# A change to a kernel

A Trainium2 kernel in raw Bass. Each change is traced through the code before it is run; then its result is given, and at the end why.

## The inputs

From the reference program:

~~~python
kernel_name = 'mk_decoder_postln_d1_seqx_r8_f287f1'
~~~

The reference program's inputs, by name, type and shape:

~~~text
x: float32 [32, 64, 128]
ctx_1024: float32 [32, 64, 128]
L0_attn_wq_sem: float32 [128, 64]
L0_attn_wk_sem: float32 [128, 64]
L0_attn_wq_geo: float32 [128, 64]
L0_attn_wk_geo: float32 [128, 64]
L0_attn_wv: float32 [128, 128]
L0_attn_wo: float32 [128, 128]
L0_attn_k_sem_null: float32 [64]
L0_attn_k_geo_null: float32 [64]
L0_attn_v_null: float32 [128]
L0_xattn_Wq: float32 [128, 128]
L0_xattn_bq: float32 [128]
L0_xattn_Wk: float32 [128, 128]
L0_xattn_bk: float32 [128]
L0_xattn_Wv: float32 [128, 128]
L0_xattn_bv: float32 [128]
L0_xattn_Wo: float32 [128, 128]
L0_xattn_bo: float32 [128]
L0_ffn_W1: float32 [8, 128, 512]
L0_ffn_b1: float32 [8, 512]
L0_ffn_W2: float32 [8, 512, 128]
L0_ffn_b2: float32 [8, 128]
L0_ffn_Wr: float32 [128, 8]
L0_ffn_br: float32 [8]
~~~

## The kernel

This version passes the check below. Parts that the changes do not touch are left out, as marked.

~~~python
from contextlib import ExitStack
import numpy as np
import concourse.bass as bass
from concourse import mybir
ALU = mybir.AluOpType
ACT = mybir.ActivationFunctionType
AX = mybir.AxisListType
F32 = mybir.dt.float32
BF16 = mybir.dt.bfloat16
I32 = mybir.dt.int32
U32 = mybir.dt.uint32
P = 128
B, T, D = 32, 64, 128
H, HD = 16, 8
E, F = 8, 512
NT = B * T // P
BPT = P // T
EPS = 1e-5
STRIPS, HPS = 4, 4
FC = F // P
SLOTS = (NT * P + E * (P - 1)) // P
REGION = NT * P + P
ROW = D + 2
NO_TOKEN = 1 << 20
SCALE = 0.5
# ... lines 26 to 33 stand in the diff
for _n, _w in CONSTS:
    COL[_n] = (_at, _at + _w)
    _at += _w
NCONST = _at
FIRST_CONSTS = COL["chan8"][0]
class Tile:
    def __init__(self, c, i=None, U=1):
        self.c, self.i, self.U = c, i, U
        self.n = c if i is None else i * U + c
    def __add__(self, k):
        return Tile(self.c + k, self.i, self.U)
    def ring(self, size):
        return self.c % size
    def turn(self, size):
        return self.c // size if self.i is None else self.i * (self.U // size) + self.c // size
def run_steps(eng, step, total, U, tail):
    looped = (total - tail) // U
    with eng.Fori(0, looped) as i:
        for c in range(U):
            step(Tile(c, i, U), False)
    for n in range(looped * U, total):
        step(Tile(n), True)
def decoder_layer(nc, a, out):
    with ExitStack() as ctx:
        def sb(name, shape, dt=F32):
            return ctx.enter_context(nc.sbuf_tensor(name, shape, dt))
        def sem(name):
            return ctx.enter_context(nc.semaphore(name))
# ... lines 62 to 72 stand in the diff
        x_all, ctxT = sb("x_all", [P, NT, D]), sb("ctxT", [P, B * T])
        pad_row = sb("pad_row", [P, ROW])
        token_ids = sb("token_ids", [P, NT], I32)
        def const(name, parts=P):
            lo, hi = COL[name]
# ... lines 78 to 93 stand in the diff
        stats2 = sb("stats2", [P, NT, 6])
        var_eps, rstd = sb("var_eps", [P, 2, NT]), sb("rstd", [P, 2, NT])
        sumT, sqk = sb("sumT", [P, 2, B]), sb("sqk", [P, 3, B])
# ... lines 97 to 114 left out
        gxT, hid, gel, gelT = sb("gxT", [P, 2, P]), sb("hid", [P, 2, F]), sb("gel", [P, 2, F]), sb("gelT", [P, 2, F])
        z, z_stats, z_mv, z_rstd = sb("z", [P, 2, D]), sb("z_stats", [P, 2, 6]), sb("z_mv", [P, 2, 2]), sb("z_rstd", [P, 2, 2])
        z_out = sb("z_out", [P, RING, D])
# ... lines 118 to 126 stand in the diff
            eps2_ready rstd2_ready x2_ready x2T_done x2T_ready logits_done lg_ready lmax_ready ld_ready lex_ready
            lsum_ready gate_ready eq_ready eqr_ready first_ready onehot_ready ranks_done counts_done slot1 slot2
            slot3 slots_ready cnt_ready row_at_ready empties_in route scattered scattered_last ef_ready e_ready
# ... lines 130 to 134 left out
        def count_first(eng, *values):
            values = [v if isinstance(v, int) else eng.to_reg(v) for v in values]
            eng.wait_ge(S["consts_in"], 16)
            return values if len(values) > 1 else values[0]
# ... lines 139 to 146 left out
        def circulants(engine, g):
            shape = [P, 4, 16, 8]
            engine.tensor_tensor(circ[:, 4 * g:4 * g + 4, :].rearrange("p t (a r) -> p t a r", r=8),
                                 const("band").rearrange("p (a r) -> p a r", r=8).unsqueeze(1).to_broadcast(shape),
                                 w_perm[:, :].rearrange("p (t r) -> p t r", r=8)[:, 4 * g:4 * g + 4, :].unsqueeze(2).to_broadcast(shape),
                                 ALU.mult).then_inc(S["circ_ready" if g == 0 else "circ_rest_ready"], 1)
        def add_empties(eng, experts_here):
            eng.wait_ge(S["cnt_ready"], 1)
# ... lines 155 to 169 stand in the diff
        def _(sp):
            def load_x(t):
                if t.i is not None or t.c >= 4:
                    sp.wait_ge(S["v_done"], t.n - 3)
                sp.dma_start(xT[:, t.ring(4), :], a["xT"][:, bass.ds(t.n * P, P)]).then_inc(x_in[t.ring(4)], 16)
            sp.dma_start(wqk[:, :], a["wqk"]).then_inc(S["wqk_in"], 16)
            load_x(Tile(0))
            sp.dma_start(consts[:, 0:FIRST_CONSTS], a["consts"][:, 0:FIRST_CONSTS]).then_inc(S["consts_in"], 16)
# ... lines 178 to 184 stand in the diff
            sp.dma_start(xattn_w[:, :, :], a["xattn_w"]).then_inc(S["weights_in"], 16)
            sp.dma_start(bo_bc[:, :], a["bo"].partition_broadcast(P)).then_inc(S["weights_in"], 16)
            sp.dma_start(ctxT[:, :], a["ctxT"]).then_inc(S["ctxT_in"], 16)
            sp.dma_start(x_all[:, :, :], a["x"].rearrange("(t p) d -> p t d", p=P)).then_inc(S["x_all_in"], 16)
            sp.dma_start(consts[:, FIRST_CONSTS:], a["consts"][:, FIRST_CONSTS:]).then_inc(S["late_consts_in"], 16)
            sp.dma_start(wr[:, :], a["wr"]).then_inc(S["router_in"], 16)
            sp.dma_start(br_bc[:, :], a["br"].partition_broadcast(P)).then_inc(S["router_in"], 16)
            sp.dma_start(token_ids[:, :], a["token_ids"]).then_inc(S["ids_in"], 16)
            sp.dma_start(pad_row[:, :], a["pad_row"].partition_broadcast(P)).then_inc(S["pad_row_in"], 16)
            sp.wait_ge(S["pad_row_in"], 16)
            sp.dma_start(rows_dram[E * REGION:, :], pad_row[:, :]).then_inc(S["empties_in"], 16)
# ... lines 196 to 198 left out
            sp.dma_start(w1[:, :], a["w1"]).then_inc(S["ffn_in"], 16)
            sp.dma_start(w2[:, :], a["w2"]).then_inc(S["ffn_in"], 16)
            sp.dma_start(b1_bc[:, :], a["b1"].partition_broadcast(P)).then_inc(S["ffn_in"], 16)
            sp.dma_start(b2_bc[:, :], a["b2"].partition_broadcast(P)).then_inc(S["ffn_in"], 16)
            def load_rows(t, static, row=None):
                r = t.ring(RING)
                row = sp.value_load(row_at[0:1, bass.ds(t.n, 1)], min_val=0, max_val=E * REGION) if row is None else row
                if not static or t.c >= RING:
                    sp.wait_ge(S["token_taken"], t.n - (RING - 1))
                sp.dma_start(g_rows[:, r, :], rows_dram[bass.ds(row, P), :]).then_inc(gathered[r], 16)
            add_empties(sp, range(E // 2))
            sp.wait_ge(S["row_at_ready"], 1)
            first_rows = [sp.value_load(row_at[0:1, n:n + 1], min_val=0, max_val=E * REGION) for n in range(RING)]
            sp.wait_ge(S["empties_in"], 16 * (E + 1))
            sp.wait_ge(S["scattered"], 16 * (NT - 4))
            sp.wait_ge(S["scattered_last"], 16 * 4)
# ... lines 215 to 217 left out
            with sp.Fori(0, n0) as i:
                for c in range(RING, 2 * RING):
                    load_rows(Tile(c, i, RING), False)
            for n in range(RING + RING * n0, SLOTS):
                load_rows(Tile(n), True)
# ... lines 223 to 268 stand in the diff
            for g in range(GROUPS):
                inverse_std(0, mv, g, "agg_ready", "eps_ready", "rstd_ready")
            pool.wait_ge(S["wperm_ready"], 1)
            circulants(nc.gpsimd, 1)
            pool.wait_ge(S["wperm_ready"], 2)
            circulants(nc.gpsimd, 2)
            circulants(nc.gpsimd, 3)
            for g in range(GROUPS - 1):
                inverse_std(1, mv2, g, "agg2_ready", "eps2_ready", "rstd2_ready")
            for g in range(GROUPS):
                if g == 1:
                    inverse_std(1, mv2, GROUPS - 1, "agg2_ready", "eps2_ready", "rstd2_ready")
                pool.wait_ge(S["slots_ready"], g + 1)
                pool.wait_ge(S["gate_ready"], g + 1)
                for t in range(4 * g, 4 * g + 4):
                    pool.indirect_dma_start(out=rows_dram, out_offset=bass.IndirectOffsetOnAxis(ap=slots[:, t:t + 1], axis=0),
                                            in_=rows[:, t, :], in_offset=None, bounds_check=E * REGION - 1,
                                            oob_is_err=False).then_inc(S["scattered" if g < GROUPS - 1 else "scattered_last"], 16)
            def deviation(t):
                r = t.ring(2)
                turn = count_first(pool, t.n + 1)
                pool.wait_ge(S["z_agg"], turn)
                nc.gpsimd.tensor_scalar(z_rstd[:, r, 0:1], z_mv[:, r, 1:2], EPS, None, ALU.add).then_inc(S["z_eps"], 1)
                pool.wait_ge(S["z_eps"], t.n + 1)
                nc.gpsimd.tensor_tensor(z_rstd[:, r, 1:2], z_rstd[:, r, 0:1], const("minus_half")[:, 0:1], ALU.pow).then_inc(S["z_rs"], 1)
            def store(t):
                q = t.ring(RING)
                turn = count_first(pool, t.n + 1)
                pool.wait_ge(S["z_ready"], turn)
# ... lines 298 to 304 left out
            run_steps(pool, finish_tile, SLOTS - 1, RING, 0)
            store(Tile(SLOTS - 1))
            for r in range(RING):
                pool.wait_ge(stored[r], 16 * ((SLOTS - 1 - r) // RING + 1))
        @block.tensor
# ... lines 310 to 317 stand in the diff
                pe.wait_ge(S["rope_done"], t.n + 1)
                if t.i is not None or t.c >= 1:
                    pe.wait_ge(S["v_ready"], t.n)
                nc.tensor.transpose(qkT_ps[:, 0:128], roped[:, r, 0:128], ident)
                nc.tensor.transpose(qkT_ps[:, 128:256], roped[:, r, 128:256], ident)
                for b in range(BPT):
                    for half in range(2):
# ... lines 325 to 376 stand in the diff
                nc.tensor.matmul(ps[:, 6, 0:128], xattn_w[:, 2, :], xattn_w[:, 3, :], start=True, stop=True)
                pe.wait_ge(S["bv_ready"], 1)
                nc.tensor.matmul(ps[:, 6, 128:256], bv_bc[:, :], xattn_w[:, 3, :], start=True, stop=True).then_inc(S["bvo_done"], 1)
            def context(g):
                bank = 6 if g == 1 else 4 + g
                if g == 0:
                    pe.wait_ge(S["ctxT_in"], 16)
                    pe.wait_ge(S["wvo_ready"], 1)
                    pe.wait_ge(S["bvo_ready"], 1)
                nc.tensor.matmul(ps[:, bank, :], ident, bvo[:, :].unsqueeze(1).to_broadcast([P, 4, P]), start=True, stop=False, skip_group_check=True)
                for c in range(4):
                    t = 4 * g + c
                    last = nc.tensor.matmul(ps[:, bank, c * P:(c + 1) * P], ctxT[:, t * P:(t + 1) * P], wvo[:, :],
                                            start=False, stop=True, skip_group_check=True)
                last.then_inc(S["cw_done"], 1)
# ... lines 392 to 394 left out
            pe.wait_ge(S["attn_in"], 16 * 4)
            turn_qk(Tile(0))
# ... lines 397 to 426 stand in the diff
                attn_step(Tile(n), True)
                if n == 0:
                    context(1)
                    pe.wait_ge(S["cw_ready"], 2)
            with pe.Fori(0, (NT - 8) // 4) as i:
                for c in range(4, 8):
                    attn_step(Tile(c, i, 4), False)
            for n in range(NT - 4, NT):
                attn_step(Tile(n), True)
            def sums(g):
                for t in range(4 * g, 4 * g + 4):
                    pe.wait_ge(S["x1_ready"], t + 1)
                    last = nc.tensor.matmul(ps[:, 0, BPT * t:BPT * (t + 1)], y_all[:, t, :], const("batch_ind"), start=True, stop=True)
                last.then_inc(S["sums_ready"], 1)
# ... lines 441 to 452 stand in the diff
            nc.tensor.matmul(ps[:, 2, 0:B], xattn_w[:, 1, :], sumT[:, 0, :], start=True, stop=True)
            nc.tensor.matmul(ps[:, 2, B:2 * B], xattn_w[:, 0, :], sumT[:, 1, :], start=True, stop=True).then_inc(S["sqk_done"], 1)
            pe.wait_ge(S["prod_ready"], 1)
            nc.tensor.matmul(ps[0:B, 3, 0:8], sqk[:, 2, :], const("chan8"), start=True, stop=True).then_inc(S["mean_done"], 1)
            pe.wait_ge(S["wt_ready"], 1)
            nc.tensor.matmul(ps[:, 3, 128:256], const("batch_rows", B), w_tiles[:, :], start=True, stop=True).then_inc(S["wtok_done"], 1)
            context(2)
            for g in range(GROUPS):
# ... lines 461 to 467 left out
                for c in range(4):
                    t = 4 * g + c
                    last = nc.tensor.matmul(ps[:, 4 + g, c * P:(c + 1) * P], circ[:, t, :], cw[:, t, :], start=True, stop=True)
                last.then_inc(S["mix_done"], 1)
            def turn_x2(g):
                for c in range(4):
                    pe.wait_ge(S["x2_ready"], 4 * g + c + 1)
                    last = nc.tensor.transpose(ps[:, 4 + g, c * P:(c + 1) * P], rows[:, 4 * g + c, 0:D], ident)
                last.then_inc(S["x2T_done"], 1)
            def router(g):
                pe.wait_ge(S["x2T_ready"], g + 1)
                for c in range(4):
                    last = nc.tensor.matmul(ps[:, g, c * E:(c + 1) * E], x2T[:, 4 * g + c, :], wr[:, :], start=True, stop=True)
                last.then_inc(S["logits_done"], 1)
            def ranks(g):
# ... lines 483 to 485 left out
                last = nc.tensor.matmul(ranks_ps, tri_b, oh, start=True, stop=False, skip_group_check=True)
                for s in range(1, 4):
                    last = nc.tensor.matmul(ranks_ps[:, E * s:], ones_b, oh[:, 0:E * (4 - s)], start=False, stop=True, skip_group_check=True)
                for t in range(4 * g):
                    last = nc.tensor.matmul(ranks_ps, ones_b, onehot[:, t:t + 1, :].to_broadcast([P, 4, E]),
                                            start=False, stop=True, skip_group_check=True)
                last.then_inc(S["ranks_done"], 1)
# ... lines 493 to 504 left out
            for t in range(NT):
                last = nc.tensor.matmul(ps[:, 0, 0:E], ones_b, onehot[:, t, :], start=(t == 0), stop=(t == NT - 1))
# ... lines 507 to 523 left out
            def turn_hidden(t):
                r = t.ring(2)
                pe.wait_ge(S["gel_ready"], t.n + 1)
                for c in range(FC):
                    last = nc.tensor.transpose(ps[:, 2 + r, c * P:(c + 1) * P], gel[:, r, c * P:(c + 1) * P], ident)
                last.then_inc(S["gelT_done"], 1)
            def down(t, static):
# ... lines 531 to 535 left out
                for c in range(FC):
                    last = nc.tensor.matmul(y_ps(r), gelT[:, r, c * P:(c + 1) * P], w2[:, bass.ds(e * (FC * D) + c * D, D)],
                                            start=(c == 0), stop=(c == FC - 1))
                last.then_inc(S["down_done"], 1)
# ... lines 540 to 567 left out
        def _(act):
            def copy(o, i):
# ... lines 570 to 579 stand in the diff
            def take_qv(t):
                r = t.ring(2)
                act.wait_ge(S["v_done"], t.n + 1)
                copy(qkT[:, r, :], qkT_ps).then_inc(S["qkT_ready"], 1)
                for half in range(2):
                    rows_h = slice(64 * half, 64 * half + 64)
                    dst = v_blocks[rows_h, t.ring(4), :].rearrange("p (g w) -> p g w", w=PAIR)
                    src = v_ps[rows_h, :].rearrange("p (g w) -> p g w", w=2 * HD)
                    last = copy(dst[:, :, half * (HD + 1):half * (HD + 1) + HD], src[:, :, half * HD:half * HD + HD])
                last.then_inc(S["v_ready"], 1)
            def exponent(t, half):
                cols_h = slice(512 * half, 512 * half + 512 + H * half)
                act.wait_ge(used[half], t.n + 1)
                nc.scalar.activation(probs[:, t.ring(2), cols_h], probs[:, t.ring(2), cols_h], ACT.Exp, scale=SCALE).then_inc(exped[half], 1)
            act.wait_ge(S["blocks_zero"], 1)
            def take_group(target, g, bank, done, ready):
                act.wait_ge(S[done], g + 1)
                copy(target[:, 4 * g:4 * g + 4, :].rearrange("p a b -> p (a b)"), ps[:, bank, :]).then_inc(S[ready], 1)
# ... lines 598 to 603 left out
            def attn_step(t, static):
                if not static or t.c >= 2:
                    take_attnT(t + -2)
                take_probsT(t, 0)
                if not static or t.c + 1 < NT:
                    exponent(t + 1, 0)
                take_probsT(t, 1)
                if not static or t.c + 3 < NT:
                    take_qv(t + 3)
                if not static or t.c + 1 < NT:
                    exponent(t + 1, 1)
# ... lines 615 to 645 left out
            def take_rows(t):
                act.wait_ge(S["gxT_done"], t.n + 1)
                copy(gxT[:, t.ring(2), :], ps[:, 4 + t.ring(2), 0:P]).then_inc(S["gxT_ready"], 1)
# ... lines 649 to 652 left out
            def take_hidden(t):
                r = t.ring(2)
                act.wait_ge(S["gelT_done"], t.n + 1)
                copy(gelT[:, r, :], ps[:, 2 + r, :]).then_inc(S["gelT_ready"], 1)
# ... lines 657 to 668 left out
        def _(dve):
# ... lines 670 to 675 left out
            def rope(t):
                r = t.ring(2)
                dve.wait_ge(S["proj_done"], t.n + 1)
                main = proj_ps[:, 0:256].rearrange("p (h c) -> p h c", c=HD)
                ra = roped[:, r, :].rearrange("p (h c) -> p h c", c=HD)
                rb = rope_b[:, r, :].rearrange("p (h c) -> p h c", c=4)
                v.tensor_tensor(ra, main, const("cos8").unsqueeze(1).to_broadcast([P, 2 * H, HD]), ALU.mult)
                for a in (0, 2):
# ... lines 684 to 709 stand in the diff
                                rden[:, r, :].unsqueeze(2).to_broadcast([P, H, HD]), ALU.mult).then_inc(S["attn_ready"], 1)
            def residual(t):
                y = y_all[:, bass.ds(t.n, 1), :].squeeze(1)
                dve.wait_ge(S["wo_done"], t.n + 1)
                v.tensor_tensor(y, wo_ps, x_all[:, bass.ds(t.n, 1), :].squeeze(1), ALU.add).then_inc(S["wo_used"], 1)
            def statistics(t):
                turn = count_first(dve, t.n + 1)
                dve.wait_ge(S["wo_used"], turn)
                v.bn_stats(stats[:, bass.ds(t.n, 1), :].squeeze(1), y_all[:, bass.ds(t.n, 1), :].squeeze(1)).then_inc(S["y_all_ready"], 1)
            v.memset(v_blocks[:, :, :], 0.0).then_inc(S["blocks_clear"], 1)
            dve.wait_ge(S["blocks_clear"], 1)
            for half in range(2):
                ones_at = v_blocks[64 * half:64 * half + 64, :, :].rearrange("p r (g w) -> p (r g) w", w=PAIR)[:, :, half * (HD + 1) + HD]
                last = v.memset(ones_at, 1.0)
            last.then_inc(S["blocks_zero"], 1)
# ... lines 725 to 753 stand in the diff
            v.tensor_copy(tri_b, const("earlier"))
# ... lines 755 to 772 stand in the diff
                for c in range(4, 8):
                    attn_step(Tile(c, i, 4), False)
# ... lines 775 to 778 left out
            def normalized(k, mean_var, source, target, t, done):
                v.tensor_scalar(target, source[:, t, :], mean_var[:, t, 0:1], rstd[:, k, t:t + 1],
                                ALU.subtract, ALU.mult).then_inc(S[done], 1)
            def first_norm(g):
                dve.wait_ge(S["rstd_ready"], g + 1)
                for t in range(4 * g, 4 * g + 4):
                    normalized(0, mv, y_all, y_all[:, t, :], t, "x1_ready")
            for n in range(NT - 4, NT):
                attn_step(Tile(n), True)
                if n < NT - 1:
# ... lines 789 to 796 stand in the diff
                statistics(Tile(n))
            aggregate(stats, mv, GROUPS - 1, "y_all_ready", "agg_ready")
            first_norm(GROUPS - 1)
            dve.wait_ge(S["sums_ready"], GROUPS)
            v.tensor_copy(sumT[:, 1, :], ps[:, 0, 0:B]).then_inc(S["sumT_ready"], 1)
            v.tensor_scalar(cols[:, 1:3], cols[:, 1:3], float(T), None, ALU.mult).then_inc(S["sk_ready"], 1)
            dve.wait_ge(S["sqk_done"], 1)
            dve.wait_ge(S["sk_ready"], 1)
            v.tensor_scalar(sqk[:, 0, :], ps[:, 2, 0:B], cols[:, 2:3], 1.0 / (H * T), ALU.add, ALU.mult).then_inc(S["sq_ready"], 1)
            dve.wait_ge(S["sq_ready"], 1)
            v.scalar_tensor_tensor(sqk[:, 2, :], ps[:, 2, B:2 * B], cols[:, 1:2], sqk[:, 0, :], ALU.add, ALU.mult).then_inc(S["prod_ready"], 1)
            dve.wait_ge(S["mean_done"], 1)
            mean = ps[0:B, 3, 0:8]
            v.tensor_reduce(wcol[:, 0:1], mean, AX.X, ALU.max).then_inc(S["m_max"], 1)
            dve.wait_ge(S["m_max"], 1)
            v.tensor_scalar(wsm[:, 0, :], mean, wcol[:, 0:1], None, ALU.subtract).then_inc(S["m_sub"], 1)
            dve.wait_ge(S["m_exp"], 1)
            v.tensor_reduce(wcol[:, 1:2], wsm[:, 1, :], AX.X, ALU.add).then_inc(S["m_sum"], 1)
# ... lines 815 to 817 left out
            v.tensor_scalar(wsm[:, 2, :], wsm[:, 1, :], wcol[:, 2:3], None, ALU.mult).then_inc(S["w_ready"], 1)
            dve.wait_ge(S["w_ready"], 1)
            v.tensor_tensor(w_tiles[:, :].rearrange("p (t c) -> p t c", c=8), const("batch_tile", B).rearrange("p (t c) -> p t c", c=8),
                            wsm[:, 2, :].unsqueeze(1).to_broadcast([B, NT, 8]), ALU.mult).then_inc(S["wt_ready"], 1)
# ... lines 822 to 824 left out
            def permute(half):
# ... lines 826 to 828 left out
                v.tensor_tensor(taps, w_tok[:, :].rearrange("p (t c) -> p t c", c=8)[:, tiles, :].unsqueeze(2).to_broadcast([P, n, 8, 8]),
                                const("tap_of").rearrange("p (r c) -> p r c", c=8).unsqueeze(1).to_broadcast([P, n, 8, 8]),
                                ALU.mult).then_inc(S["wtaps"], 1)
                dve.wait_ge(S["wtaps"], half + 1)
                v.tensor_reduce(w_perm[:, :].rearrange("p (t r) -> p t r", r=8)[:, tiles, :], taps, AX.X, ALU.add).then_inc(S["wperm_ready"], 1)
# ... lines 834 to 955 left out
            def z_statistics(t, static):
                r = t.ring(2)
                turn = count_first(dve, t.n + 1)
# ... lines 959 to 962 left out
                turn = count_first(dve, t.n + 1)
                dve.wait_ge(S["z_st"], turn)
# ... lines 965 to 984 left out
def shape_constants():
# ... lines 986 to 997 left out
    c["batch_tile"] = (p[:, None] // BPT == p[None] // 8)
    c["tap_of"] = ((p[:, None, None] - np.arange(8)[None, :, None]) % 8 == np.arange(8)[None, None]).reshape(P, 64)
    c["band"] = (p[:, None] // T == p[None] // T) & ((p[:, None] - p[None]) % T < 8)
    c["batch_ind"] = (p[:, None] // T == np.arange(BPT)[None])
    c["rev8"] = np.broadcast_to(8 - np.arange(8)[None], (P, 8))
    c["thresholds"] = np.broadcast_to(P * np.arange(16)[None], (P, 16))
# ... lines 1004 to 1010 stand in the diff
    c["earlier"] = p[:, None] < p[None]
    f32 = np.concatenate([c[n].astype(np.float32) for n, _ in CONSTS], 1)
    ids = (P * np.arange(NT)[None] + p[:, None]).astype(np.int32)
    pad = np.zeros(ROW, np.int32)
    pad[D + 1] = NO_TOKEN
    return f32, ids, pad.view(np.float32)
def kernel(**inputs):
# ... lines 1018 to 1021 left out
    L = "L0_attn_"
    def headed(geo, sem):
        return np.concatenate([geo.reshape(-1, H, 4), sem.reshape(-1, H, 4)], 2).reshape(-1, P)
# ... lines 1025 to 1027 left out
    knull = headed(g[L + "k_geo_null"][None], g[L + "k_sem_null"][None])[0]
    arrays = {
        "consts": f32, "token_ids": ids, "pad_row": pad,
        "x": x, "xT": x.T, "ctxT": g["ctx_1024"].reshape(B * T, D).T,
        "wqk": np.concatenate([headed(g[L + "wq_geo"], g[L + "wq_sem"]), headed(g[L + "wk_geo"], g[L + "wk_sem"])], 1),
# ... lines 1033 to 1047 left out
~~~

## The check

Each version is built for the chip and then run in the instruction-level simulator with its race detector on. The run must end, and the outputs must be finite and agree with the reference within bounds. A version can fail by a data race, a semaphore race, a deadlock, NaN or inf, wrong values, a read of memory that it has not written, or a refusal by the build. The simulator fills memory that was never written with NaN and refuses most reads of bytes that still belong to an earlier tile.

## Change 1, to the kernel above

~~~diff
--- before.py
+++ after.py
@@ -26,8 +26,9 @@
 RING = 6
 GROUPS = NT // 4
 PAIR = 2 * (HD + 1)
+KW = T + 1
 CONSTS = [("ident", 128), ("cos8", 8), ("sin4", 4), ("strip", 4), ("strip_head", 4), ("head16", 16), ("causal", T),
-          ("same_pos", T), ("chan8", 8), ("batch_rows", 128), ("batch_tile", 128), ("tap_of", 64),
+          ("chan8", 8), ("batch_rows", 128), ("batch_tile", 128), ("tap_of", 64),
           ("band", 128), ("batch_ind", 2), ("rev8", 8), ("thresholds", 16), ("upto8", 64), ("region_at", E), ("slot_row", SLOTS),
           ("slot_j", SLOTS), ("minus_half", 16), ("earlier", P)]
 COL, _at = {}, 0
@@ -62,11 +63,11 @@
         rows_dram = nc.dram_tensor("token_rows", (E * REGION + P, ROW), F32, kind="Internal").ap()
         ps = ctx.enter_context(nc.psum_tensor("ps", [P, 8, 512], F32))
         consts = sb("consts", [P, NCONST])
-        cb = sb("cb", [P, 2 * P], BF16)
+        cb = sb("cb", [P, 3 * P + KW], BF16)
         wqk, wv, wo = sb("wqk", [P, 256]), sb("wv", [P, P]), sb("wo", [P, P])
         xattn_w = sb("xattn_w", [P, 4, P])
         cols = sb("cols", [P, 4])
-        vnull_bc, bo_bc = sb("vnull_bc", [16, P]), sb("bo_bc", [P, P])
+        vnull_bc, bo_bc = sb("vnull_bc", [P, P]), sb("bo_bc", [P, P])
         wr, br_bc = sb("wr", [P, E]), sb("br_bc", [P, E])
         w1, w2 = sb("w1", [P, E * F]), sb("w2", [P, E * FC * D])
         b1_bc, b2_bc = sb("b1_bc", [P, E * F]), sb("b2_bc", [P, E * D])
@@ -78,16 +79,17 @@
             return consts[0:parts, lo:hi]
         ident = const("ident")
         tri_b, ones_b = cb[:, 0:P], cb[:, P:2 * P]
-        knull, vnull = sb("knull", [P, H]), sb("vnull", [H, H * (HD + 1)])
+        ident_b, causal_b = cb[:, 2 * P:3 * P], cb[:, 3 * P:3 * P + KW]
+        vnull = sb("vnull", [P, H * (HD + 1)])
         bv_bc, wvo, bvo = sb("bv_bc", [P, P]), sb("wvo", [P, P]), sb("bvo", [P, P])
         xT = sb("xT", [P, 4, P])
         roped, rope_b = sb("roped", [P, 2, 256]), sb("rope_b", [P, 2, 128])
-        qkT, q_strips, k4 = sb("qkT", [P, 2, 2 * P]), sb("q_strips", [P, 2, STRIPS, P]), sb("k4", [P, 2, 2, BPT, HPS, T])
+        qkT, k4 = sb("qkT", [P, 2, 2 * P]), sb("k4", [P, 2, BPT, HPS, KW])
         v_blocks = sb("v_blocks", [P, 4, BPT * 8 * PAIR])
-        null_s = sb("null_s", [P, 2, H])
-        row_max, row_max2 = sb("row_max", [P, 2, H]), sb("row_max2", [P, 2, H])
+        row_max = sb("row_max", [P, 2, H])
         probs = sb("probs", [P, 2, H * T + H])
-        probsT, nullT = sb("probsT", [P, 2, 8, P]), sb("nullT", [16, 2, P])
+        probsT = sb("probsT", [P, 2, 8, P])
+        null_v, weighed = sb("null_v", [P, 2, H * (HD + 1)]), sb("weighed", [P, 2, H * (HD + 1)])
         rden, attn, attnT = sb("rden", [P, 2, H]), sb("attn", [P, 2, P]), sb("attnT", [P, 2, P])
         y_all, y2_all = sb("y_all", [P, NT, D]), sb("y2_all", [P, NT, D])
         stats, mv, mv2 = sb("stats", [P, NT, 6]), sb("mv", [P, NT, 2]), sb("mv2", [P, NT, 2])
@@ -118,9 +120,8 @@
         S = {name: sem(name) for name in """
             wqk_in consts_in late_consts_in router_in weights_in attn_in x_in0 x_in1 x_in2 x_in3 x_all_in ctxT_in
             ffn_in ids_in pad_row_in mask_ready blocks_clear blocks_zero knull_ready vnull_ready bv_ready
-            wvo_ready bvo_done bvo_ready proj_done rope_b_done rope_done v_done qkT_ready null_taken k4_ready
-            v_ready null_done exp0 exp1 scored0 scored1 used0 used1 max_a0 max_a1 max0 max1 probsT_done0
-            probsT_done1 probsT_ready attn_done attn_r attn_ready attnT_done attnT_ready wo_done wo_used
+            wvo_ready bvo_done bvo_ready proj_done rope_b_done rope_done v_done qkT_ready k4_ready
+            v_ready exp0 exp1 scored used0 used1 max_ready probsT_done probsT_ready null_v_ready attn_done attn_w attn_r attn_ready attnT_done attnT_ready wo_done wo_used
             y_all_ready agg_ready eps_ready rstd_ready x1_ready sums_ready sumT_ready sqk_done sk_ready sq_ready
             prod_ready mean_done m_max m_sub m_exp m_sum m_rec w_ready wt_ready wtok_done wtok_ready wtaps
             wperm_ready cw_done cw_ready circ_ready circ_rest_ready mix_done y2_ready y2_stats agg2_ready
@@ -155,15 +156,13 @@
             for e in experts_here:
                 count = eng.value_load(cnt_i[0:1, e:e + 1], min_val=0, max_val=NT * P)
                 eng.dma_start(rows_dram[bass.ds(count + e * REGION, P), :], pad_row[:, :]).then_inc(S["empties_in"], 16)
-        scored, used, max_a, maxed, exped = ([S[f"{k}{half}"] for half in range(2)] for k in ("scored", "used", "max_a", "max", "exp"))
-        probsT_done = [S["probsT_done0"], S["probsT_done1"]]
+        used, exped = ([S[f"{k}{half}"] for half in range(2)] for k in ("used", "exp"))
         gathered = [S[f"gathered{r}"] for r in range(RING)]
         stored = [S[f"out_st{r}"] for r in range(RING)]
-        scores_ps = [ps[:, half, :].rearrange("p (h k) -> p h k", k=T) for half in range(2)]
-        nullT_ps, wo_ps = ps[0:16, 2, 0:P], ps[:, 2, 128:256]
-        probsT_ps = [ps[:, 4 + half, :] for half in range(2)]
+        strips_ps = ps[:, 0:STRIPS, 0:HPS * KW].rearrange("p s (h k) -> p s h k", k=KW)
+        probsT_ps = ps[:, 4, :]
+        proj_ps, wo_ps = ps[:, 5, 0:256], ps[:, 5, 256:384]
         attn_ps, attnT_ps = ps[:, 6, 0:H * (HD + 1)], ps[:, 6, 256:384]
-        proj_ps, null_ps = ps[:, 3, 0:256], ps[:, 3, 256:256 + H]
         qkT_ps, v_ps = ps[:, 7, 0:256], ps[:, 7, 256:512]
         block = ctx.enter_context(nc.Block())
         @block.sync
@@ -178,7 +177,7 @@
             sp.dma_start(wv[:, :], a["wv"]).then_inc(S["attn_in"], 16)
             load_x(Tile(1))
             sp.dma_start(cols[:, :], a["cols"]).then_inc(S["attn_in"], 16)
-            sp.dma_start(vnull_bc[:, :], a["v_null"].partition_broadcast(16)).then_inc(S["attn_in"], 16)
+            sp.dma_start(vnull_bc[:, :], a["v_null"].partition_broadcast(P)).then_inc(S["attn_in"], 16)
             load_x(Tile(2))
             sp.dma_start(wo[:, :], a["wo"]).then_inc(S["attn_in"], 16)
             load_x(Tile(3))
@@ -223,46 +222,56 @@
         @block.gpsimd
         def _(pool):
             def rope_add(t):
-                turn, blocks = count_first(pool, t.n + 1, t.n * 4)
+                turn, blocks = count_first(pool, t.n + 1, t.n)
                 pool.wait_ge(S["rope_b_done"], turn)
                 if t.i is not None or t.c >= 2:
                     pool.wait_ge(S["k4_ready"], blocks)
                 r = t.ring(2)
                 ra = roped[:, r, :].rearrange("p (h c) -> p h c", c=HD)[:, :, 0:4]
                 nc.gpsimd.tensor_tensor(ra, ra, rope_b[:, r, :].rearrange("p (h c) -> p h c", c=4), ALU.add).then_inc(S["rope_done"], 1)
-            def qk_blocks(t):
+            def k_blocks(t):
                 turn = count_first(pool, t.n + 1)
                 pool.wait_ge(S["qkT_ready"], turn)
-                pool.wait_ge(S["rope_done"], 2 if t.i is None and t.c == 0 else turn)
-                r = t.ring(2)
-                for half in range(2):
-                    rows_h = slice(64 * half, 64 * half + 64)
-                    strips = slice(2 * half, 2 * half + 2)
-                    nc.gpsimd.tensor_tensor(q_strips[rows_h, r, strips, :], qkT[rows_h, r, 0:P].unsqueeze(1).to_broadcast([64, 2, P]),
-                                            const("strip")[rows_h, strips].unsqueeze(2).to_broadcast([64, 2, P]), ALU.mult).then_inc(S["k4_ready"], 1)
-                    src = qkT[rows_h, r, P:2 * P].rearrange("p (b k) -> p b k", b=BPT).unsqueeze(2).to_broadcast([64, BPT, HPS, T])
-                    m = const("strip_head")[rows_h, :].unsqueeze(1).unsqueeze(3).to_broadcast([64, BPT, HPS, T])
-                    nc.gpsimd.tensor_tensor(k4[rows_h, r, half, :, :, :], src, m, ALU.mult).then_inc(S["k4_ready"], 1)
+                r = t.ring(2)
+                src = qkT[:, r, P:2 * P].rearrange("p (b k) -> p b k", b=BPT).unsqueeze(2).to_broadcast([P, BPT, HPS, T])
+                m = const("strip_head").unsqueeze(1).unsqueeze(3).to_broadcast([P, BPT, HPS, T])
+                nc.gpsimd.tensor_tensor(k4[:, r, :, :, 0:T], src, m, ALU.mult).then_inc(S["k4_ready"], 1)
+            def null_values(t):
+                turn, before = count_first(pool, t.n + 1, t.n - 1 if t.i is not None or t.c >= 2 else 0)
+                pool.wait_ge(exped[1], turn)
+                if t.i is not None or t.c >= 2:
+                    pool.wait_ge(S["attn_w"], before)
+                r = t.ring(2)
+                weights = probs[:, r, H * T:H * T + H].unsqueeze(2).to_broadcast([P, H, HD + 1])
+                nc.gpsimd.tensor_tensor(null_v[:, r, :].rearrange("p (h w) -> p h w", w=HD + 1), weights,
+                                        vnull[:, :].rearrange("p (h w) -> p h w", w=HD + 1), ALU.mult).then_inc(S["null_v_ready"], 1)
             rope_add(Tile(0))
             rope_add(Tile(1))
-            pool.wait_ge(S["mask_ready"], 1)
-            qk_blocks(Tile(0))
-            qk_blocks(Tile(1))
+            k_blocks(Tile(0))
+            k_blocks(Tile(1))
             rope_add(Tile(2))
-            qk_blocks(Tile(2))
+            k_blocks(Tile(2))
             rope_add(Tile(3))
+            pool.wait_ge(S["vnull_ready"], 1)
             def attn_step(t, static):
-                qk_blocks(t + 3)
+                null_values(t)
+                if not static or t.c + 3 < NT:
+                    k_blocks(t + 3)
                 if not static or t.c + 4 < NT:
                     rope_add(t + 4)
-            run_steps(pool, attn_step, NT - 3, 4, 1)
+            for n in range(4):
+                attn_step(Tile(n), True)
+            with pool.Fori(0, (NT - 8) // 4) as i:
+                for c in range(4, 8):
+                    attn_step(Tile(c, i, 4), False)
+            for n in range(NT - 4, NT):
+                attn_step(Tile(n), True)
             def inverse_std(k, mean_var, g, ready, eps_done, done):
                 tiles = slice(4 * g, 4 * g + 4)
                 pool.wait_ge(S[ready], 4 * g + 4)
                 nc.gpsimd.tensor_scalar(var_eps[:, k, tiles], mean_var[:, tiles, 1], EPS, None, ALU.add).then_inc(S[eps_done], 1)
                 pool.wait_ge(S[eps_done], g + 1)
                 nc.gpsimd.tensor_tensor(rstd[:, k, tiles], var_eps[:, k, tiles], const("minus_half")[:, tiles], ALU.pow).then_inc(S[done], 1)
-            pool.wait_ge(S["k4_ready"], 4 * NT)
             pool.wait_ge(S["ids_in"], 16)
             nc.gpsimd.tensor_copy(rows[:, :, D + 1:D + 2].bitcast(I32).squeeze(2), token_ids[:, :])
             pool.wait_ge(S["late_consts_in"], 16)
@@ -310,8 +319,8 @@
         def _(pe):
             def project(t):
                 pe.wait_ge(x_in[t.ring(4)], (t.turn(4) + 1) * 16)
-                if t.i is not None or t.c >= 2:
-                    pe.wait_ge(S["null_taken"], 1 if t.i is None and t.c == 2 else t.n - 2)
+                if t.i is not None or t.c >= 1:
+                    pe.wait_ge(S["rope_b_done"], t.n)
                 nc.tensor.matmul(proj_ps, xT[:, t.ring(4), :], wqk[:, :], start=True, stop=True).then_inc(S["proj_done"], 1)
             def turn_qk(t):
                 r = t.ring(2)
@@ -325,52 +334,50 @@
                         last = nc.tensor.matmul(v_ps[64 * half:64 * half + 64, b * P:(b + 1) * P], xT[:, t.ring(4), b * T:(b + 1) * T],
                                                 wv[:, :], start=True, stop=True)
                 last.then_inc(S["v_done"], 1)
-            def scores(t, half):
-                r = t.ring(2)
-                if half == 0:
-                    pe.wait_ge(S["k4_ready"], (t + 1).n * 4)
+            def scores(t):
+                r = t.ring(2)
                 if t.i is not None or t.c >= 1:
-                    pe.wait_ge(used[half], t.n)
-                for s in range(2):
+                    pe.wait_ge(used[0], t.n)
+                    pe.wait_ge(used[1], t.n)
+                for s in range(STRIPS):
+                    nc.tensor.matmul(ps[:, s, 0:HPS * KW], ident_b, causal_b.unsqueeze(1).to_broadcast([P, HPS, KW]),
+                                     start=True, stop=False, skip_group_check=True)
+                pe.wait_ge(S["k4_ready"], (t + 1).n)
+                for s in range(STRIPS):
+                    rows_s = slice(32 * s, 32 * s + 32)
                     for b in range(BPT):
-                        last = nc.tensor.matmul(ps[b * T:(b + 1) * T, half, 256 * s:256 * s + 256],
-                                                q_strips[:, r, 2 * half + s, b * T:(b + 1) * T],
-                                                k4[:, r, half, b, :, :], start=True, stop=True)
-                last.then_inc(scored[half], 1)
-                if half == 0:
-                    pe.wait_ge(S["rope_b_done"], t.n + 3 if t.i is not None else 2 if t.c == 0 else min(t.c + 3, NT))
-                    nc.tensor.matmul(null_ps, qkT[:, r, 0:P], knull[:, :], start=True, stop=True).then_inc(S["null_done"], 1)
+                        last = nc.tensor.matmul(ps[b * T:(b + 1) * T, s, 0:HPS * KW], qkT[rows_s, r, b * T:(b + 1) * T],
+                                                k4[rows_s, r, b, :, :].rearrange("p h k -> p (h k)"),
+                                                start=False, stop=True, skip_group_check=True)
+                last.then_inc(S["scored"], 1)
             def turn_probs(t, half):
                 r = t.ring(2)
                 pe.wait_ge(exped[half], t.n + 1)
-                if half == 0 and (t.i is not None or t.c >= 1):
-                    pe.wait_ge(S["probsT_ready"], t.n)
+                if half == 1 or t.i is not None or t.c >= 1:
+                    pe.wait_ge(S["probsT_ready"], t.n * 2 + half)
                 for c in range(4 * half, 4 * half + 4):
-                    last = nc.tensor.transpose(probsT_ps[half][:, (c % 4) * P:(c % 4 + 1) * P], probs[:, r, c * P:(c + 1) * P], ident)
-                if half == 1:
-                    if t.i is not None or t.c >= 3:
-                        pe.wait_ge(S["wo_used"], t.n - 2)
-                    last = nc.tensor.transpose(nullT_ps, probs[:, r, H * T:H * T + H], ident)
-                last.then_inc(probsT_done[half], 1)
+                    last = nc.tensor.transpose(probsT_ps[:, (c % 4) * P:(c % 4 + 1) * P], probs[:, r, c * P:(c + 1) * P], ident)
+                last.then_inc(S["probsT_done"], 1)
             def mix_values(t):
                 r = t.ring(2)
-                pe.wait_ge(S["probsT_ready"], t.n + 1)
+                pe.wait_ge(S["probsT_ready"], t.n * 2 + 2)
                 pe.wait_ge(S["v_ready"], t.n + 1)
                 if t.i is not None or t.c >= 1:
                     pe.wait_ge(S["attnT_ready"], t.n)
-                nc.tensor.matmul(attn_ps, nullT[:, r, :], vnull[:, :], start=True, stop=False, skip_group_check=True)
                 for c in range(8):
                     for b in range(BPT):
                         at = PAIR * (8 * b + c)
                         last = nc.tensor.matmul(ps[b * T:(b + 1) * T, 6, PAIR * c:PAIR * (c + 1)], probsT[:, r, c, b * T:(b + 1) * T],
-                                                v_blocks[:, t.ring(4), at:at + PAIR], start=False, stop=True, skip_group_check=True)
+                                                v_blocks[:, t.ring(4), at:at + PAIR], start=True, stop=True)
                 last.then_inc(S["attn_done"], 1)
             def turn_attn(t):
                 pe.wait_ge(S["attn_ready"], t.n + 1)
                 nc.tensor.transpose(attnT_ps, attn[:, t.ring(2), :], ident).then_inc(S["attnT_done"], 1)
-            def project_out(t, read):
+            def project_out(t):
                 pe.wait_ge(S["attnT_ready"], t.n + 1)
-                pe.wait_ge(S["probsT_ready"], read.n + 1)
+                if t.i is not None or t.c >= 1:
+                    pe.wait_ge(S["wo_used"], t.n)
+                pe.wait_ge(S["rope_b_done"], (t + 6).n if t.i is not None else min(t.c + 6, NT))
                 nc.tensor.matmul(wo_ps, attnT[:, t.ring(2), :], wo[:, :], start=True, stop=True).then_inc(S["wo_done"], 1)
             def context_weights():
                 pe.wait_ge(S["weights_in"], 32)
@@ -397,30 +404,27 @@
             project(Tile(1))
             context_weights()
             turn_qk(Tile(1))
+            pe.wait_ge(S["mask_ready"], 1)
             pe.wait_ge(S["knull_ready"], 1)
-            scores(Tile(0), 0)
-            scores(Tile(0), 1)
+            scores(Tile(0))
             project(Tile(2))
             context(0)
             turn_qk(Tile(2))
             project(Tile(3))
-            pe.wait_ge(S["vnull_ready"], 1)
             pe.wait_ge(S["cw_ready"], 1)
             def attn_step(t, static):
-                if not static or t.c + 1 < NT:
-                    scores(t + 1, 0)
                 if not static or t.c >= 2:
                     turn_attn(t + -2)
                 turn_probs(t, 0)
                 if not static or t.c + 1 < NT:
-                    scores(t + 1, 1)
+                    scores(t + 1)
                 turn_probs(t, 1)
                 if not static or t.c >= 1:
                     mix_values(t + -1)
                 if not static or t.c + 3 < NT:
                     turn_qk(t + 3)
                 if not static or t.c >= 2:
-                    project_out(t + -2, t)
+                    project_out(t + -2)
                 if not static or t.c + 4 < NT:
                     project(t + 4)
             for n in range(4):
@@ -441,12 +445,10 @@
             pe.wait_ge(S["late_consts_in"], 16)
             turn_attn(Tile(NT - 2))
             mix_values(Tile(NT - 1))
-            pe.wait_ge(S["wo_used"], NT - 2)
-            project_out(Tile(NT - 2), Tile(NT - 1))
+            project_out(Tile(NT - 2))
             sums(0)
             turn_attn(Tile(NT - 1))
-            pe.wait_ge(S["wo_used"], NT - 1)
-            project_out(Tile(NT - 1), Tile(NT - 1))
+            project_out(Tile(NT - 1))
             for g in range(1, GROUPS):
                 sums(g)
             pe.wait_ge(S["sumT_ready"], 1)
@@ -570,10 +572,8 @@
                 return nc.scalar.activation(o, i, ACT.Copy)
             def take_probsT(t, half):
                 r = t.ring(2)
-                act.wait_ge(probsT_done[half], t.n + 1)
-                last = copy(probsT[:, r, 4 * half:4 * half + 4, :].rearrange("p a b -> p (a b)"), probsT_ps[half])
-                if half == 1:
-                    copy(nullT[:, r, :], nullT_ps).then_inc(S["probsT_ready"], 1)
+                act.wait_ge(S["probsT_done"], t.n * 2 + 1 + half)
+                copy(probsT[:, r, 4 * half:4 * half + 4, :].rearrange("p a b -> p (a b)"), probsT_ps).then_inc(S["probsT_ready"], 1)
             def take_attnT(t):
                 act.wait_ge(S["attnT_done"], t.n + 1)
                 copy(attnT[:, t.ring(2), :], attnT_ps).then_inc(S["attnT_ready"], 1)
@@ -684,26 +684,28 @@
                     last = v.tensor_tensor(rb[:, :, a:a + 2], main[:, :, 2 - a:4 - a],
                                            const("sin4")[:, a:a + 2].unsqueeze(1).to_broadcast([P, 2 * H, 2]), ALU.mult)
                 last.then_inc(S["rope_b_done"], 1)
-            def take_null(t):
-                dve.wait_ge(S["null_done"], t.n + 1)
-                v.tensor_copy(null_s[:, t.ring(2), :], null_ps).then_inc(S["null_taken"], 1)
-            def subtract_max(t, half):
-                r = t.ring(2)
-                heads = slice(8 * half, 8 * half + 8)
-                dve.wait_ge(scored[half], t.n + 1)
-                v.tensor_reduce(row_max[:, r, heads], scores_ps[half], AX.X, ALU.max).then_inc(max_a[half], 1)
-                dve.wait_ge(max_a[half], t.n + 1)
-                dve.wait_ge(S["null_taken"], t.n + 1)
-                v.tensor_tensor(row_max2[:, r, heads], row_max[:, r, heads], null_s[:, r, heads], ALU.max).then_inc(maxed[half], 1)
-                dve.wait_ge(maxed[half], t.n + 1)
-                if half == 1:
-                    v.tensor_tensor(probs[:, r, H * T:H * T + H], null_s[:, r, :], row_max2[:, r, :], ALU.subtract)
-                v.tensor_tensor(probs[:, r, 512 * half:512 * half + 512].rearrange("p (h k) -> p h k", k=T), scores_ps[half],
-                                row_max2[:, r, heads].unsqueeze(2).to_broadcast([P, 8, T]), ALU.subtract).then_inc(used[half], 1)
+            def subtract_max(t):
+                r = t.ring(2)
+                dve.wait_ge(S["scored"], t.n + 1)
+                v.tensor_reduce(row_max[:, r, :].rearrange("p (s h) -> p s h", h=HPS), strips_ps, AX.X, ALU.max).then_inc(S["max_ready"], 1)
+                dve.wait_ge(S["max_ready"], t.n + 1)
+                for half in range(2):
+                    if half == 1:
+                        if t.i is not None or t.c >= 2:
+                            dve.wait_ge(S["null_v_ready"], t.n - 1)
+                        v.tensor_tensor(probs[:, r, H * T:H * T + H].rearrange("p (s h) -> p s h", h=HPS), strips_ps[:, :, :, T],
+                                        row_max[:, r, :].rearrange("p (s h) -> p s h", h=HPS), ALU.subtract)
+                    top = row_max[:, r, 8 * half:8 * half + 8].rearrange("p (s h) -> p s h", h=HPS)
+                    v.tensor_tensor(probs[:, r, 512 * half:512 * half + 512].rearrange("p (s h k) -> p s h k", h=HPS, k=T),
+                                    strips_ps[:, 2 * half:2 * half + 2, :, 0:T], top.unsqueeze(3).to_broadcast([P, 2, HPS, T]),
+                                    ALU.subtract).then_inc(used[half], 1)
             def normalize(t):
                 r = t.ring(2)
-                heads = attn_ps.rearrange("p (h w) -> p h w", w=HD + 1)
+                heads = weighed[:, r, :].rearrange("p (h w) -> p h w", w=HD + 1)
                 dve.wait_ge(S["attn_done"], t.n + 1)
+                dve.wait_ge(S["null_v_ready"], t.n + 1)
+                v.tensor_tensor(weighed[:, r, :], attn_ps, null_v[:, r, :], ALU.add).then_inc(S["attn_w"], 1)
+                dve.wait_ge(S["attn_w"], t.n + 1)
                 v.reciprocal(rden[:, r, :], heads[:, :, HD]).then_inc(S["attn_r"], 1)
                 dve.wait_ge(S["attn_r"], t.n + 1)
                 v.tensor_tensor(attn[:, r, :].rearrange("p (h w) -> p h w", w=HD), heads[:, :, 0:HD],
@@ -725,29 +727,24 @@
             dve.wait_ge(S["consts_in"], 16)
             dve.wait_ge(S["wqk_in"], 16)
             rope(Tile(0))
-            for half in range(2):
-                other = slice(64 - 64 * half, 128 - 64 * half)
-                v.tensor_copy(k4[other, :, half, :, :, :].rearrange("p r b h k -> p r (b h) k"),
-                              const("causal")[other, :].unsqueeze(1).unsqueeze(1).to_broadcast([64, 2, BPT * HPS, T]))
-                last = v.tensor_copy(q_strips[other, :, 2 * half:2 * half + 2, :].rearrange("p r s (b k) -> p r (s b) k", k=T),
-                                     const("same_pos")[other, :].unsqueeze(1).unsqueeze(1).to_broadcast([64, 2, 2 * BPT, T]))
-            last.then_inc(S["mask_ready"], 1)
+            v.tensor_copy(ident_b, ident)
+            v.memset(causal_b[:, T:KW], 0.0)
+            v.tensor_copy(causal_b[:, 0:T], const("causal")).then_inc(S["mask_ready"], 1)
             rope(Tile(1))
             dve.wait_ge(S["attn_in"], 64)
-            v.tensor_scalar(knull[:, :], const("head16"), cols[:, 0:1], None, ALU.mult).then_inc(S["knull_ready"], 1)
+            v.tensor_scalar(k4[:, :, :, :, T].rearrange("p r b h -> p (r b) h"), const("strip_head").unsqueeze(1).to_broadcast([P, 2 * BPT, HPS]),
+                            cols[:, 0:1], None, ALU.mult).then_inc(S["knull_ready"], 1)
             vnull_h = vnull[:, :].rearrange("p (h w) -> p h w", w=HD + 1)
-            v.tensor_tensor(vnull_h[:, :, 0:HD], ident[0:H, 0:H].unsqueeze(2).to_broadcast([H, H, HD]),
-                            vnull_bc[:, :].rearrange("p (h w) -> p h w", w=HD), ALU.mult)
-            v.tensor_copy(vnull_h[:, :, HD], ident[0:H, 0:H]).then_inc(S["vnull_ready"], 1)
+            v.memset(vnull_h[:, :, HD], 1.0)
+            v.tensor_copy(vnull_h[:, :, 0:HD], vnull_bc[:, :].rearrange("p (h w) -> p h w", w=HD)).then_inc(S["vnull_ready"], 1)
             v.tensor_scalar(bv_bc[:, :], ident, 0.0, cols[:, 3:4], ALU.mult, ALU.add).then_inc(S["bv_ready"], 1)
             dve.wait_ge(S["weights_in"], 32)
             dve.wait_ge(S["bvo_done"], 1)
             v.tensor_copy(wvo[:, :], ps[:, 6, 0:128]).then_inc(S["wvo_ready"], 1)
             v.tensor_tensor(bvo[:, :], ps[:, 6, 128:256], bo_bc[:, :], ALU.add).then_inc(S["bvo_ready"], 1)
-            take_null(Tile(0))
-            subtract_max(Tile(0), 0)
-            subtract_max(Tile(0), 1)
+            subtract_max(Tile(0))
             rope(Tile(2))
+            rope(Tile(3))
             dve.wait_ge(S["ctxT_in"], 16)
             v.tensor_reduce(sumT[:, 0, :], ctxT[:, :].rearrange("p (b k) -> p b k", k=T), AX.X, ALU.add)
             dve.wait_ge(S["late_consts_in"], 16)
@@ -755,18 +752,15 @@
             v.memset(ones_b, 1.0)
             dve.wait_ge(S["x_all_in"], 16)
             def attn_step(t, static):
-                if not static or t.c + 3 < NT:
-                    rope(t + 3)
-                if not static or t.c >= 3:
-                    residual(t + -3)
                 if not static or t.c + 1 < NT:
-                    take_null(t + 1)
-                    subtract_max(t + 1, 0)
-                    subtract_max(t + 1, 1)
-                if not static or t.c >= 3:
-                    statistics(t + -3)
+                    subtract_max(t + 1)
                 if not static or t.c >= 1:
                     normalize(t + -1)
+                if not static or t.c + 4 < NT:
+                    rope(t + 4)
+                if not static or t.c >= 2:
+                    residual(t + -2)
+                    statistics(t + -2)
             for n in range(4):
                 attn_step(Tile(n), True)
             with dve.Fori(0, (NT - 8) // 4) as i:
@@ -789,8 +783,6 @@
                     aggregate(stats, mv, n - (NT - 4), "y_all_ready", "agg_ready")
                 if n >= NT - 3:
                     first_norm(n - (NT - 3))
-            residual(Tile(NT - 3))
-            statistics(Tile(NT - 3))
             normalize(Tile(NT - 1))
             for n in (NT - 2, NT - 1):
                 residual(Tile(n))
@@ -1004,7 +996,6 @@
     c["region_at"] = np.broadcast_to(REGION * np.arange(E)[None], (P, E))
     c["slot_row"] = np.broadcast_to(P * np.arange(SLOTS)[None], (P, SLOTS))
     c["upto8"] = np.broadcast_to((np.arange(8)[None] <= np.arange(8)[:, None]).reshape(1, 64), (P, 64))
-    c["same_pos"] = p[:, None] % T == np.arange(T)[None]
     c["slot_j"] = np.broadcast_to(np.arange(SLOTS)[None], (P, SLOTS))
     c["minus_half"] = np.full((P, 16), -0.5)
     c["causal"] = np.where(np.arange(T)[None] <= (p % T)[:, None], 0.0, -1e30)
~~~

### Trace

1. The hunks, in order.
   - Constants: `KW = 65`; `same_pos` goes.
   - SBUF: `cb` grows to 449 bf16 columns. `vnull_bc` and `vnull` span 128 partitions. `q_strips`, `knull`, `null_s`, `row_max2` and `nullT` go. `k4` becomes [P,2,2,4,65]; `null_v` and `weighed` are new.
   - Semaphores: `scored`, `max_ready` and `probsT_done` are merged; `null_v_ready` and `attn_w` are new.
   - PSUM: scores in banks 0-3, probsT in 4, proj and wo in 5, attn in 6, qkT and v in 7.
   - sync: the vnull broadcast. gpsimd: `k_blocks`, `null_values`, and a removed `k4_ready` wait.
   - PE: a causal seed plus row-strip scores, one probsT bank, `start=True` mixing, and new waits in `project` and `project_out`.
   - ACT: `take_probsT`. DVE: `subtract_max`, `normalize`, setup, step order and tail. Constants function: `same_pos` goes.

2. Constants and space. `causal` still precedes `chan8`, so `FIRST_CONSTS` covers it, and no printed line still uses `same_pos`. `k4` falls from 8192 to 4160 bytes and 4096 bytes of `q_strips` go, while `null_v` plus `weighed` add 2304, so space shrinks. `cb` is 898 bytes, not a multiple of 4. Whether the next fp32 tensor is aligned rests on the allocator, which no printed line shows; a small build risk stays.

3. Score arithmetic. The seed `ident_b` times `causal_b` gives causal[m,k] for each of 4 heads, and 0 in column 64. 260 fp32 are 1040 bytes, inside one bank. Strip s then adds q over rows 32s to 32s+31 against `k4` masked by `strip_head`, giving head 4s+h. Column 64 of `k4` is `strip_head` times `cols[:,0]`, the null key. -1e30 stays finite in bf16. Does the second `b` lose the seed? It uses `start=False`, and the seed's `start=True` covered all four quadrants, so both halves accumulate.

4. Row tiles. Could two row tiles collide in one bank? Strip s writes only bank s. The seed spans all rows and is not a disjoint row tile. The Trainium skill's tensor-engine page has MATMULs starting and completing in program order, and lists operand starts 0/32/64/96. K=32 with M=64 at outputs 0 and 64 fits those starts.

5. Who writes the new operands? `ident_b`, the null column and `causal_b` precede `mask_ready`, which PE waits for. DVE writes `k4[..., T]` before `knull_ready`, also awaited. Pool writes 0:T, disjoint bytes. `vnull` has its ones column and its values before `vnull_ready`, which Pool awaits ahead of `null_values`. The increments ride on the last instruction of a DVE FIFO.

6. `k4` and `qkT` reuse. `k_blocks(t+3)` writes slot (t+1)%2. It waits `qkT_ready >= t+4`, hence ACT `take_qv(t+3)`, hence PE `turn_qk(t+3)`, issued after `scores(t+1)`. For t=0: `k_blocks(3)` follows `scores(1)`. In the prologue `k_blocks(2)` needs `turn_qk(2)`, after `scores(0)`. `take_qv(t+3)` overwrites `qkT` only after `scores(t+1)`, which itself waited for `k_blocks(t+1)`.

7. Banks 0-3. `scores(t)` waits `used[0] >= t` and `used[1] >= t`. The null read at `strips_ps[:, :, :, T]` precedes the increment of `used[1]` on DVE. The reduction is awaited through `max_ready`. The last tile's read ends before `turn_probs(15,1)` through `exped[1]`, so `sums(0)` on bank 0 is safe.

8. Bank 4. `turn_probs(t,0)` waits `probsT_ready >= 2t`, half 1 waits 2t+1, and ACT waits `probsT_done` at 2t+1 and 2t+2. For t=5 the values are 10, 11 and 11, 12. `mix_values(5)` waits 12. `context(0)` also uses bank 4, but `cw_ready >= 1` precedes the loop.

9. Bank 5 is the risky share: can DVE `residual(t-2)` read wo while PE `project(t+4)` writes proj? DVE runs `rope(t+4)` first, which waits `proj_done >= t+5`, so that write has finished before `residual`. The next PE write is `project_out(t-1)`, waiting `wo_used >= t-1` and `rope_b_done >= t+5`. At PE step 2: `project_out(0)` waits `rope_b_done >= 6`, given by `rope(5)` in DVE step 1. At step 11: `project_out(9)` waits 15, given by `rope(14)` in step 10. From step 12 the minimum is 16 and no project follows. `project(t+4)` stands after `project_out(t-2)`, which has waited for `residual(t-3)`.

10. Bank 6. `mix_values(t)` with `start=True` makes single-matmul groups, so cleared bits lose no partial sum; 8 chunks of 18 columns fill 144. In `normalize`, DVE's sole PSUM read is the `weighed` add, complete before `attn_ready`; `turn_attn` waits for that, and the next mix waits `attnT_ready`. `context(1)` is finished by `cw_ready >= 2` before `mix_values(0)`.

11. Null path. `null_values(t)` waits `exped[1] >= t+1`, and from t=2 `attn_w >= t-1`, so `normalize(t-2)` has read the slot. `subtract_max(t)` waits `null_v_ready >= t-1` before rewriting the null weights of tile t-2. `normalize(t)` waits `null_v_ready >= t+1`, then `attn_w` before reading `weighed`. The sum adds exp(null)·v and exp(null)·1, giving numerator and denominator. The maximum covers column 64.

12. `roped` reuse. `rope(t+4)` waits for `project(t+4)`, issued after `turn_qk(t+3)`, so `turn_qk(t+2)` and `rope_add(t+2)` are finished. `rope(3)` in the prologue follows `turn_qk(2)` likewise.

13. Could the new order hang? Prologue: `subtract_max(0)` needs `scores(0)`, which needs `k_blocks(0)`, which needs `rope_add(1)`; `rope(1)` precedes it. `rope(3)` needs `project(3)`, which needs `turn_qk(2)` and `rope(2)`. In step t, `turn_qk(t+3)` needs `rope_add(t+3)` from Pool step t-1, whose `rope(t+3)` is DVE step t-1. `exponent(t+1,0)` needs `scores(t+1)`, which needs only `subtract_max(t)`. All point backward. ACT's prologue is left out.

14. Tail. DVE step 15 does `residual(13)`, so dropping the extra call is right. Tiles 8-11 have statistics by n=14, when group 2 is aggregated. `project_out(14)` waits 14 and `project_out(15)` waits 15. The removed Pool wait guarded no buffer written in the printed lines after it.

15. Weighing: no ordering or value fault follows. The riskiest new access is `residual` on shared bank 5, closed by `rope(t+4)` waiting on `proj_done` and by `project_out`'s two waits. Remaining doubt is builder acceptance of 32-by-64 fp32 tiles and the odd `cb` size. The forecast is a pass.

Verdict before the run: it passes the check (chance of passing: 77 in 100).

### Result

The version deadlocked.

~~~text
DeadlockException: Deadlock detected!
simulate(): machine quiescent with 23 timeline(s) still parked — deadlock:
  core 0 I-126: parked on SemWait { wait: SyncWait { sync_type: semaphore, id: 201, ant_name: Some("cnt_ready"), wait_mode: sem_ge_imm, wait_value: Some(1), wait_reg: None }, receive_overhead_ns: 0 }
  core 0 I-1657: parked on SemWait { wait: SyncWait { sync_type: semaphore, id: 143, ant_name: Some("attn_ready"), wait_mode: sem_ge_imm, wait_value: Some(14), wait_reg: None }, receive_overhead_ns: 29 }
  core 0 I-2747: parked on SemWait { wait: SyncWait { sync_type: semaphore, id: 134, ant_name: Some("used0"), wait_mode: sem_ge_imm, wait_value: Some(16), wait_reg: None }, receive_overhead_ns: 8 }
[cut]
~~~

## Trying a fix

`attn_ready` 14 is PE's `turn_attn` of tile 13, set by `normalize(13)` in DVE step 14; `used0` 16 is ACT's `exponent` of tile 15, set by `subtract_max(15)` in the same step. `cnt_ready` 1 waits in `add_empties`, downstream. The DVE line is cut. After DVE step 13, `first_norm(0)` waits `rstd_ready` 1. Pool gives that only after its attention loop, where the added `null_values(15)` waits `exped[1]` 16, hence DVE step 14: a cycle. The old Pool loop awaited no exponent. Step 13 of the trace left this tail out. `first_norm(0)` must follow step 14; groups 1 and 2 keep their order behind it. Delaying it on DVE leaves Pool's order alone. The later `first_norm` calls are outside the cycle.

~~~diff
--- before.py
+++ after.py
@@ -782,6 +782,7 @@
                 if n < NT - 1:
                     aggregate(stats, mv, n - (NT - 4), "y_all_ready", "agg_ready")
-                if n >= NT - 3:
-                    first_norm(n - (NT - 3))
+                if n >= NT - 2:
+                    first_norm(n - (NT - 2))
+            first_norm(GROUPS - 2)
             normalize(Tile(NT - 1))
             for n in (NT - 2, NT - 1):
~~~

Step 14 supplies `used` 16 and `attn_w` 14 before `first_norm(0)` waits, so `null_values(15)` can finish and `inverse_std` can run. Group 2 is aggregated after step 14, so `first_norm(2)` after the loop finds its `rstd_ready`. `x1_ready` still counts to 16 in tile order. No space or semaphore is added. The remaining risk is a race or value fault beyond the point where the run stopped; a pass is likely. Chance of passing: 85 in 100.

The patched version passed the check.

The passing run confirms that moving `first_norm(0)` behind DVE step 14 breaks the cycle; the patched version was not run on a chip. The fault is cured. "`first_norm(0)` must follow step 14" was stricter than the cycle asks: with Pool's order kept, it need only follow `subtract_max(15)` and `normalize(13)` inside that step. What is given up is early normalizing: groups 0 and 1 each come one step later, while group 2 still follows step 15. Group 1 need not have moved, since `aggregate` for it follows step 13; it could stay at n = 14 behind group 0.

## Why change 1 failed

Engines synchronize only through semaphores, as the Trainium skill's architecture page states. Each engine's wait also holds back whatever its own stream issues later, and if the wait itself rests on a count from that later work, neither ever comes. By the code's own waits a chip would hang too (not run).

Before the change Pool's last steps were `qk_blocks`, tied to `qkT_ready` and `rope_done`. `qkT_ready` = 16 comes from `take_qv(15)` in ACT step 12, so Pool could reach `inverse_std` while DVE stood at n = 13.

The trace in hindsight. Step 13 went wrong. It asked "Could the new order hang?", followed the prologue and one general step, and concluded "All point backward." It followed DVE's last four steps no further than the body of `attn_step`. Its clause that `scores(t+1)` "needs only `subtract_max(t)`" is also false: `scores` waits for `k4_ready` as well. The step also leaves out that `exponent(t+1,0)` waits for `used[0]` from `subtract_max(t+1)`. The conclusion of step 15, "no ordering or value fault follows", is false for the same missing cycle.

Step 14 came closest. It checked the tail's counts, treated the removed `pool.wait_ge(S["k4_ready"], 4 * NT)` as a matter of buffers, and never asked what Pool must now finish before `inverse_std`. The diff answers it: `null_values(t)` adds `pool.wait_ge(exped[1], turn)`, and the Pool loop now runs to tile 15. Tracing that last count back to the DVE step that produces it, and reading what DVE issues ahead of that step, would have shown the hang.

Step 11's counts for the null path hold, and the patched version keeps them. Step 2's build doubt about the size of `cb` did not materialize, since the version reached the simulator.

To carry over. When a change adds a wait to one engine's stream, list what that engine issues behind it, the code after a loop included, and check whether another engine waits for any of that before producing what the new wait needs.
